# A change to a kernel

A Trainium2 kernel in Tile for eight cores. Each change is traced through the code before it is run; then its result is given, and at the end why.

## The inputs

From the reference program:

~~~python
kernel_name = 'mk_xattn_ffn_d1_seqx_r4_9a0e3e'
~~~

The reference program's inputs, by name, type and shape, before any split over the cores:

~~~text
x: bfloat16 [1, 2048, 256]
ctx_512: bfloat16 [1, 1601, 128]
L0_xattn_Wq: bfloat16 [256, 256]
L0_xattn_Wkv: bfloat16 [512, 128]
L0_xattn_Wo: bfloat16 [256, 256]
L0_ffn_kernel_router_DE: bfloat16 [256, 8]
L0_ffn_kernel_gating_EDF: bfloat16 [8, 256, 512]
L0_ffn_kernel_up_EDF: bfloat16 [8, 256, 512]
L0_ffn_kernel_down_EFD: bfloat16 [8, 512, 256]
~~~

## The kernel

This version passes the check below.

~~~python
import contextlib
import numpy as np
import concourse.bass as bass
from concourse import mybir
from concourse.masks import make_identity
from concourse.kernels.custom_comms.mesh import tile_mesh_allgather_device
F32 = mybir.dt.float32
BF = mybir.dt.bfloat16
ACT = mybir.ActivationFunctionType
ALU = mybir.AluOpType
T = 256
QB = 64
NB = T // QB
S = 1601
NJ = 12
E = 8
FF = 512
def input_shard_spec():
    return {"x": (None, ("core_a", "core_b", "hbm"), None)}
def _consts():
    c = np.zeros((128, 436), np.float32)
    p = np.arange(128)
    c[:, 0] = (p // 16) % 2 == 0
    c[:, 1] = (p // 16) % 2 == 1
    for h in range(8):
        c[:, 2 + h] = p // 16 == h
        c[:, 18 + 8 + h] = p // 16 == h
    for h in range(16):
        c[h, 34 + h % 2] = 1.0
        a = 164 + (h // 2) * 34 + (h % 2) * 17
        c[h, a:a + 17] = 1.0
    c[:, 36:164] = np.eye(128)
    return c
def kernel(tc, ins, outs):
    nc = tc.nc
    x_d = ins["x"][0]
    z_d = ins["ctx_512"][0]
    wq_d, wkv_d, wo_d = ins["L0_xattn_Wq"], ins["L0_xattn_Wkv"], ins["L0_xattn_Wo"]
    wr_d = ins["L0_ffn_kernel_router_DE"]
    wg_d, wu_d, wd_d = (ins["L0_ffn_kernel_gating_EDF"], ins["L0_ffn_kernel_up_EDF"],
                        ins["L0_ffn_kernel_down_EFD"])
    out_d = outs[0][0]
    const_d = nc.inline_tensor(_consts(), name="kconsts")
    with contextlib.ExitStack() as st:
        cp = st.enter_context(tc.sbuf_pool(name="cp", bufs=1))
        wk = st.enter_context(tc.sbuf_pool(name="wk", bufs=2))
        ptp = st.enter_context(tc.sbuf_pool(name="ptp", bufs=8))
        ps_s = st.enter_context(tc.psum_pool(name="ps_s", bufs=2))
        ps_o = st.enter_context(tc.psum_pool(name="ps_o", bufs=2))
        ps_g = st.enter_context(tc.psum_pool(name="ps_g", bufs=2))
        ps_m = ps_g
        ET = mybir.EngineType
        st.enter_context(tc.manual_schedule(engines={ET.PE, ET.Activation, ET.DVE}))
        cst = cp.tile([128, 436], F32, name="cst")
        x_sb = cp.tile([128, 2, 256], BF, name="x_sb")
        z_sb = cp.tile([128, 13, 128], BF, name="z_sb")
        z64 = cp.tile([128, 128], BF, name="z64")
        wkv_sb = cp.tile([128, 4, 128], BF, name="wkv_sb")
        wq_sb = cp.tile([128, 2, 256], BF, name="wq_sb")
        wo_sb = cp.tile([128, 2, 256], BF, name="wo_sb")
        xr = x_d.rearrange("(t p) d -> p t d", p=128)
        wkvr = wkv_d.rearrange("(o p) l -> p o l", p=128)
        nc.sync.dma_start(out=x_sb[:, 0], in_=xr[:, 0])
        nc.scalar.dma_start(out=wkv_sb[:, 0], in_=wkvr[:, 0])
        nc.sync.dma_start(out=z_sb[:, 0:4, :], in_=z_d[0:512, :].rearrange("(j p) l -> p j l", p=128))
        nc.scalar.dma_start(out=wq_sb[:], in_=wq_d.rearrange("(o p) i -> p o i", p=128))
        nc.sync.dma_start(out=cst[:, 0:36], in_=const_d[:, 0:36])
        nc.sync.dma_start(out=z_sb[:, 4:8, :], in_=z_d[512:1024, :].rearrange("(j p) l -> p j l", p=128))
        nc.sync.dma_start(out=wkv_sb[:, 1:4], in_=wkvr[:, 1:4])
        nc.sync.dma_start(out=z_sb[:, 8:12, :], in_=z_d[1024:1536, :].rearrange("(j p) l -> p j l", p=128))
        nc.sync.dma_start(out=x_sb[:, 1], in_=xr[:, 1])
        nc.sync.dma_start(out=z64[0:64, :], in_=z_d[1536:1600, :])
        nc.sync.dma_start(out=z64[64:128, :], in_=z_d[1536:1600, :])
        nc.sync.dma_start(out=z_sb[0:1, 12, :], in_=z_d[1600:1601, :])
        nc.sync.dma_start(out=cst[:, 36:436], in_=const_d[:, 36:436])
        nc.sync.dma_start(out=wo_sb[:], in_=wo_d.rearrange("(o p) i -> p o i", p=128))
        x_res = cp.tile([64, NB, 256], BF, name="x_res")
        nc.sync.dma_start(out=x_res[:], in_=x_d.rearrange("(b p) d -> p b d", p=64))
        wr_b = cp.tile([128, 2, 8], BF, name="wr_b")
        nc.sync.dma_start(out=wr_b[:], in_=wr_d.rearrange("(k p) e -> p k e", p=128))
        wg = cp.tile([128, E, 2, FF], BF, name="wg")
        wu = cp.tile([128, E, 2, FF], BF, name="wu")
        wd = cp.tile([128, E, 4, 256], BF, name="wd")
        for e in range(E):
            nc.sync.dma_start(out=wg[:, e], in_=wg_d[e].rearrange("(k p) f -> p k f", p=128))
            nc.sync.dma_start(out=wu[:, e], in_=wu_d[e].rearrange("(k p) f -> p k f", p=128))
            nc.sync.dma_start(out=wd[:, e], in_=wd_d[e].rearrange("(f p) d -> p f d", p=128))
        zz = cp.tile([128, 512], BF, name="zz")
        nc.vector.memset(zz[:], 0.0)
        def warm(n, w=512):
            dum = ps_g.tile([128, 512], F32, name="dum", tag="g")
            for _ in range(n):
                nc.tensor.matmul(dum[:, 0:w], zz[:, 0:128], zz[:, 0:w])
        warm(5)
        tb = cp.tile([1, 1], F32, name="tb")
        nc.scalar.activation(tb[:], zz[0:1, 0:1], ACT.Exp)
        identb = cp.tile([128, 128], BF, name="identb")
        make_identity(nc, identb[:])
        ident = cst[:, 36:164]
        nhalf = cp.tile([128, 2], F32, name="nhalf")
        nc.gpsimd.memset(nhalf[:], -0.5)
        onesb = cp.tile([64, 128], BF, name="onesb")
        nc.gpsimd.memset(onesb[:], 1.0)
        V = cp.tile([128, NJ, 16, 17], BF, name="V")
        VL = cp.tile([128, 4, 2, 34], BF, name="VL")
        v1r = cp.tile([1, 16, 17], BF, name="v1r")
        def rstd_of(mv, n, w, out):
            ve = wk.tile([128, 2], F32, name="ve")
            nc.vector.tensor_scalar(ve[0:n, 0:w], mv, 1e-5, None, ALU.add)
            nc.gpsimd.tensor_tensor(out, ve[0:n, 0:w], nhalf[0:n, 0:w], ALU.pow)
        vcopy = nc.vector.tensor_copy
        acopy = nc.scalar.copy
        xn = cp.tile([128, 2, 256], BF, name="xn")
        ln = []
        for t in range(2):
            st1 = cp.tile([128, 6], F32, name=f"st1{t}")
            mv1 = cp.tile([128, 2], F32, name=f"mv1{t}")
            rs1 = cp.tile([128, 1], F32, name=f"rs1{t}")
            ln.append((st1, mv1, rs1))
        def ln_a(t):
            st1, mv1, rs1 = ln[t]
            nc.vector.bn_stats(st1[:], x_sb[:, t, :])
            nc.vector.bn_aggr(mv1[:], st1[:])
            rstd_of(mv1[:, 1:2], 128, 1, rs1[:])
        def ln_b(t):
            st1, mv1, rs1 = ln[t]
            nc.vector.tensor_scalar(xn[:, t, :], x_sb[:, t, :], mv1[:, 0:1], rs1[:], ALU.subtract, ALU.mult)
        wkvT = cp.tile([128, 512], BF, name="wkvT")
        wqT = cp.tile([128, 2, 256], BF, name="wqT")
        zT = cp.tile([128, 13 * 128], BF, name="zT")
        zT1 = cp.tile([128, 1], BF, name="zT1")
        KT = [cp.tile([128, 13 * 128], BF, name=f"KT{u}") for u in range(2)]
        K1 = [cp.tile([128, 1], F32, name=f"K1{u}") for u in range(2)]
        xnT = cp.tile([128, 2, 256], BF, name="xnT")
        Qp = [cp.tile([128, 2, T], BF, name=f"Qp{u}") for u in range(2)]
        Qz = [cp.tile([128, 4, 2, 128], BF, name=f"Qz{u}") for u in range(2)]
        for u in range(2):
            nc.gpsimd.memset(Qz[u][:], 0.0)
        def ztrans(c, eng):
            pz = ps_g.tile([128, 512], BF, name="pz", tag="g")
            for i in range(4):
                nc.tensor.transpose(pz[:, i * 128:(i + 1) * 128], z_sb[:, 4 * c + i, :], identb[:])
            eng(zT[:, c * 512:(c + 1) * 512], pz[:])
        def kproj(u, c, eng):
            pk = ps_g.tile([128, 512], F32, name="pk", tag="g")
            nc.tensor.matmul(pk[:], wkvT[:, u * 128:(u + 1) * 128], zT[:, c * 512:(c + 1) * 512])
            eng(KT[u][:, c * 512:(c + 1) * 512], pk[:])
        def vproj(j0, eng):
            pv = ps_g.tile([128, 2, 256], F32, name="pv", tag="g")
            for i in range(2):
                nc.tensor.matmul(pv[:, i, :], zT[:, (j0 + i) * 128:(j0 + i + 1) * 128], wkvT[:, 256:512])
            eng(V[:, j0:j0 + 2, :, 0:16], pv[:].rearrange("p i (h d) -> p i h d", d=16))
        def xtrans(t):
            px = ps_g.tile([128, 2, 128], BF, name="px", tag="g")
            for k in range(2):
                nc.tensor.transpose(px[:, k, :], xn[:, t, k * 128:(k + 1) * 128], identb[:])
            vcopy(xnT[:, :, t * 128:(t + 1) * 128], px[:])
        def qproj(u, t, split):
            ts = slice(t * 128, (t + 1) * 128)
            pqq = ps_g.tile([128, 128], F32, name="pqq", tag="g")
            for k in range(2):
                nc.tensor.matmul(pqq[:], wqT[:, k, u * 128:(u + 1) * 128], xnT[:, k, ts],
                                 start=(k == 0), stop=(k == 1))
            nc.vector.tensor_scalar(Qp[u][:, 0, ts], pqq[:], cst[:, 0:1], None, ALU.mult)
            if split:
                nc.scalar.mul(Qp[u][:, 1, ts], pqq[:], cst[:, 1:2])
            else:
                nc.vector.tensor_scalar(Qp[u][:, 1, ts], pqq[:], cst[:, 1:2], None, ALU.mult)
            if t == 0:
                for g in range(4):
                    rs = slice(32 * g, 32 * g + 32)
                    nc.gpsimd.tensor_copy(Qz[u][rs, g], Qp[u][rs, :, 0:128])
        ln_a(0)
        pw = ps_g.tile([128, 128], BF, name="pw", tag="g")
        nc.tensor.transpose(pw[:], wkv_sb[:, 0, :], identb[:])
        acopy(wkvT[:, 0:128], pw[:])
        warm(1)
        pz = ps_g.tile([128, 512], BF, name="pz0", tag="g")
        for i in range(4):
            nc.tensor.transpose(pz[:, i * 128:(i + 1) * 128], z_sb[:, i, :], identb[:])
        acopy(zT[:, 0:256], pz[:, 0:256])
        ln_b(0)
        vcopy(zT[:, 256:512], pz[:, 256:512])
        pq = ps_g.tile([128, 2, 256], BF, name="pq", tag="g")
        for k in range(2):
            for o in range(2):
                nc.tensor.transpose(pq[:, k, o * 128:(o + 1) * 128], wq_sb[:, o, k * 128:(k + 1) * 128], identb[:])
        vcopy(wqT[:], pq[:])
        xtrans(0)
        pk = ps_g.tile([128, 512], F32, name="pk0", tag="g")
        for i in range(2):
            nc.tensor.matmul(pk[:, 256 * i:256 * i + 256], wkvT[:, 0:128], zT[:, 256 * i:256 * i + 256])
        acopy(KT[0][:, 0:512], pk[:])
        qproj(0, 0, False)
        nc.gpsimd.memset(V[:, :, :, 16:17], 1.0)
        nc.gpsimd.memset(VL[:], 0.0)
        nc.gpsimd.memset(VL[0:64, :, 0, :].rearrange("p g (a c) -> p g a c", a=2)[:, :, :, 16:17], 1.0)
        nc.gpsimd.memset(VL[64:128, :, 1, :].rearrange("p g (a c) -> p g a c", a=2)[:, :, :, 16:17], 1.0)
        nc.gpsimd.memset(v1r[:], 1.0)
        wr = cp.tile([128, 2, 8], F32, name="wr")
        nc.gpsimd.tensor_copy(wr[:], wr_b[:])
        woT = cp.tile([128, 2, 256], BF, name="woT")
        wops = []
        for o in range(2):
            for par in range(2):
                wop = cp.tile([128, 8, 16], BF, name=f"wop{o}{par}")
                nc.gpsimd.tensor_copy(wop[:], wo_sb[:, o, :].rearrange("p (r a d) -> p r a d", a=2, d=16)[:, :, par, :])
                wops.append(wop)
        V1 = cp.tile([16, 272], BF, name="V1")
        P1 = cp.tile([16, NB, 2, QB], BF, name="P1")
        kbs = [cp.tile([128, 16], BF, name=f"kb{u}") for u in range(2)]
        def wkv_rest():
            pw = ps_g.tile([128, 384], BF, name="pwr", tag="g")
            for o in range(3):
                nc.tensor.transpose(pw[:, o * 128:(o + 1) * 128], wkv_sb[:, o + 1, :], identb[:])
            vcopy(wkvT[:, 128:512], pw[:])
        def left_t():
            pz = ps_g.tile([128, 256], BF, name="pz3", tag="g")
            nc.tensor.transpose(pz[:, 0:128], z64[:], identb[:])
            nc.tensor.transpose(pz[:, 128:129], z_sb[0:1, 12, :], identb[0:1, 0:1])
            vcopy(zT[:, 1536:1664], pz[:, 0:128])
            vcopy(zT1[:], pz[:, 128:129])
        def left_k():
            for u in range(2):
                pk = ps_g.tile([128, 65], F32, name="pk3", tag="g")
                nc.tensor.matmul(pk[:, 0:64], wkvT[:, u * 128:(u + 1) * 128], zT[:, 1536:1600])
                nc.tensor.matmul(pk[:, 64:65], wkvT[:, u * 128:(u + 1) * 128], zT1[:])
                vcopy(KT[u][:, 1536:1600], pk[:, 0:64])
                vcopy(K1[u][:], pk[:, 64:65])
                nc.vector.tensor_scalar(kbs[u][:], cst[:, 2 + 16 * u:18 + 16 * u], K1[u][:], None, ALU.mult)
        def left_v():
            pv = ps_g.tile([128, 256], F32, name="pv3", tag="g")
            nc.tensor.matmul(pv[:], zT[:, 1536:1664], wkvT[:, 256:512])
            for u in range(2):
                sl = slice(64 * u, 64 * u + 64)
                for a in range(2):
                    vcopy(VL[sl, :, u, 17 * a:17 * a + 16],
                          pv[sl, 128 * u:128 * u + 128].rearrange("p (g a d) -> p g a d", a=2, d=16)[:, :, a, :])
        def left_v1():
            pv1 = ps_g.tile([1, 256], F32, name="pv1", tag="g")
            nc.tensor.matmul(pv1[:], zT1[:], wkvT[:, 256:512])
            vcopy(v1r[:, :, 0:16], pv1[:].rearrange("p (h d) -> p h d", d=16))
        def left_v1b():
            pv1b = ps_g.tile([16, 272], F32, name="pv1b", tag="g")
            nc.tensor.matmul(pv1b[:], onesb[0:1, 0:16], v1r[:].rearrange("p h d -> p (h d)"))
            nc.vector.tensor_tensor(V1[:], pv1b[:], cst[0:16, 164:436], ALU.mult)
        def wo_t(o):
            pw2 = ps_g.tile([128, 2, 128], BF, name="pw2", tag="g")
            for par in range(2):
                nc.tensor.transpose(pw2[:, par, :], wops[2 * o + par][:].rearrange("p r d -> p (r d)"), identb[:])
            vcopy(woT[:, :, o * 128:(o + 1) * 128], pw2[:])
        p1 = cp.tile([16, T], F32, name="p1")
        def key1_s():
            ps1 = ps_g.tile([16, 256], F32, name="ps1", tag="g")
            n = 0
            for u in range(2):
                for par in range(2):
                    nc.tensor.matmul(ps1[:], kbs[u][:], Qp[u][:, par, :], start=(n == 0), stop=(n == 3))
                    n += 1
            nc.scalar.activation(p1[:], ps1[:], ACT.Exp, scale=0.25)
            for par in range(2):
                nc.vector.tensor_scalar(P1[:, :, par, :], p1[:].rearrange("p (b q) -> p b q", b=NB),
                                        cst[0:16, 34 + par:35 + par], None, ALU.mult)
        def prologue_rest():
            for f in (lambda: ztrans(1, vcopy), wkv_rest, lambda: kproj(0, 1, vcopy), lambda: ztrans(2, vcopy),
                      lambda: kproj(0, 2, vcopy), lambda: vproj(0, vcopy), lambda: vproj(2, vcopy),
                      lambda: qproj(1, 0, False), lambda: kproj(1, 0, vcopy), lambda: vproj(4, vcopy),
                      lambda: vproj(6, vcopy), lambda: kproj(1, 1, vcopy), lambda: vproj(8, vcopy),
                      lambda: vproj(10, vcopy), left_t, lambda: kproj(1, 2, vcopy), lambda: ln_a(1),
                      left_k, lambda: ln_b(1), left_v, left_v1, lambda: xtrans(1), left_v1b,
                      lambda: qproj(0, 1, False), lambda: qproj(1, 1, False), lambda: wo_t(0), lambda: wo_t(1),
                      key1_s):
                f()
                yield
        def chain(b, o_ps, ctx):
            r = wk.tile([128, 8], F32, name="r")
            on = wk.tile([128, 8, 16], F32, name="on")
            for a in range(2):
                sl = slice(64 * a, 64 * a + 64)
                nc.vector.reciprocal(r[sl, :], o_ps[sl, :, 17 * a + 16])
                nc.vector.tensor_tensor(on[sl, :, :], o_ps[sl, :, 17 * a:17 * a + 16],
                                        r[sl, :].unsqueeze(2).to_broadcast([64, 8, 16]), ALU.mult)
            for _ in range(2):
                yield
            pt = ps_m.tile([128, 128], F32, name="pt", tag="g")
            nc.tensor.transpose(pt[:], on[:].rearrange("p r d -> p (r d)"), ident)
            oT = wk.tile([128, 2, 128], BF, name="oT")
            vcopy(oT[:, 0, :], pt[:])
            nc.vector.tensor_tensor(oT[:, 1, :], pt[:], oT[:, 0, :], ALU.subtract)
            for _ in range(2):
                yield
            pw3 = ps_m.tile([64, 256], F32, name="pw3", tag="g")
            n = 0
            for hl in range(2):
                for a in range(2):
                    nc.tensor.matmul(pw3[:], oT[:, hl, 64 * a:64 * a + 64], woT[:, a, :], start=(n == 0), stop=(n == 3))
                    n += 1
            x1 = wk.tile([64, 256], F32, name="x1")
            nc.vector.tensor_tensor(x1[:], pw3[:], x_res[:, b, :], ALU.add)
            st2 = wk.tile([64, 6], F32, name="st2")
            mv2 = wk.tile([64, 2], F32, name="mv2")
            rs2 = wk.tile([64, 1], F32, name="rs2")
            nc.vector.bn_stats(st2[:], x1[:])
            nc.vector.bn_aggr(mv2[:], st2[:])
            rstd_of(mv2[:, 1:2], 64, 1, rs2[:])
            xn2 = wk.tile([64, 256], F32, name="xn2")
            nc.vector.tensor_scalar(xn2[:], x1[:], mv2[:, 0:1], rs2[:], ALU.subtract, ALU.mult)
            for _ in range(4):
                yield
            px2 = ps_m.tile([128, 2, 64], F32, name="px2", tag="g")
            for k in range(2):
                nc.tensor.transpose(px2[:, k, :], xn2[:, k * 128:(k + 1) * 128], cst[0:64, 36:100])
            xT = wk.tile([128, 2, 64], F32, name="xT")
            xTb = wk.tile([128, 2, 64], BF, name="xTb")
            vcopy(xT[:], px2[:])
            vcopy(xTb[:], px2[:])
            for _ in range(2):
                yield
            pr = ps_m.tile([64, 8], F32, name="pr", tag="g")
            for k in range(2):
                nc.tensor.matmul(pr[:], xT[:, k, :], wr[:, k, :], start=(k == 0), stop=(k == 1))
            lg = wk.tile([64, 8], F32, name="lg")
            vcopy(lg[:], pr[:])
            m8 = wk.tile([64, 8], F32, name="m8")
            nc.vector.max(m8[:], lg[:])
            nm = wk.tile([64, 1], F32, name="nm")
            nc.vector.tensor_scalar(nm[:], m8[:, 0:1], -1.0, None, ALU.mult)
            for _ in range(2):
                yield
            pe = wk.tile([64, 8], F32, name="pe")
            sm = wk.tile([64, 1], F32, name="sm")
            nc.scalar.activation(pe[:], lg[:], ACT.Exp, bias=nm[:], accum_out=sm[:])
            rr = wk.tile([64, 1], F32, name="rr")
            nc.vector.reciprocal(rr[:], sm[:])
            for _ in range(2):
                yield
            ep = wk.tile([64, 8], F32, name="ep")
            nc.scalar.activation(ep[:], pe[:], ACT.Exp, scale=rr[:])
            me = wk.tile([64, 8], F32, name="me")
            s2 = wk.tile([64, 1], F32, name="s2")
            nc.vector.scalar_tensor_tensor(me[:], lg[:], m8[:, 1:2], ep[:], ALU.is_ge, ALU.mult, accum_out=s2[:])
            r2 = wk.tile([64, 1], F32, name="r2")
            nc.vector.reciprocal(r2[:], s2[:])
            w = wk.tile([64, 8], BF, name="w")
            nc.vector.tensor_scalar(w[:], me[:], r2[:], 0.5, ALU.mult, ALU.mult)
            wdg = wk.tile([64, 8, 64], BF, name="wdg")
            nc.vector.tensor_tensor(wdg[:], identb[0:64, 0:64].unsqueeze(1).to_broadcast([64, 8, 64]),
                                    w[:].unsqueeze(2).to_broadcast([64, 8, 64]), ALU.mult)
            for _ in range(4):
                yield
            pwb = ps_m.tile([128, 8, 64], F32, name="pwb", tag="g")
            nc.tensor.matmul(pwb[:].rearrange("p e t -> p (e t)"), onesb[:], wdg[:].rearrange("p e t -> p (e t)"))
            xw = wk.tile([128, 2, 8, 64], BF, name="xw")
            for k in range(2):
                nc.vector.tensor_tensor(xw[:, k], pwb[:], xTb[:, k, :].unsqueeze(1).to_broadcast([128, 8, 64]), ALU.mult)
            ctx.update(x1=x1, xTb=xTb, xw=xw)
            for _ in range(2):
                yield
        every = cp.tile([64, NB, 8, 256], BF, name="every")
        def experts(b, ctx):
            x1, xTb, xw = ctx["x1"], ctx["xTb"], ctx["xw"]
            if b + 1 in d_tiles:
                pd, fresh = d_tiles[b + 1], False
            else:
                pd, fresh = ps_o.tile([128, 2, 64], F32, name="pd", tag="o"), True
            prev = None
            def down(e, h):
                for dd in range(2):
                    for f in range(4):
                        nc.tensor.matmul(pd[:, dd, :], wd[:, e, f, dd * 128:(dd + 1) * 128], h[:, f, :],
                                         start=(fresh and e == 0 and f == 0 and dd == 0), stop=(e == E - 1 and f == 3),
                                         skip_group_check=True)
            for e in range(E):
                pg = ps_g.tile([128, 2, 4, 64], F32, name="pg", tag="g")
                for f in range(4):
                    for k in range(2):
                        nc.tensor.matmul(pg[:, 0, f, :], wg[:, e, k, f * 128:(f + 1) * 128], xTb[:, k, :],
                                         start=(k == 0), stop=(k == 1))
                yield
                for f in range(4):
                    for k in range(2):
                        nc.tensor.matmul(pg[:, 1, f, :], wu[:, e, k, f * 128:(f + 1) * 128], xw[:, k, e, :],
                                         start=(k == 0), stop=(k == 1))
                yield
                th = wk.tile([128, 4, 64], F32, name="th")
                nc.scalar.activation(th[:], pg[:, 0], ACT.Tanh, scale=0.5)
                a = wk.tile([128, 4, 64], F32, name="a")
                nc.vector.scalar_tensor_tensor(a[:], th[:], 1.0, pg[:, 0], ALU.add, ALU.mult)
                h = wk.tile([128, 4, 64], BF, name="h")
                nc.vector.tensor_tensor(h[:], a[:], pg[:, 1], ALU.mult)
                if prev is not None:
                    down(*prev)
                prev = (e, h)
                yield
            down(*prev)
            ds = wk.tile([128, 2, 64], F32, name="ds")
            vcopy(ds[:], pd[:, :, :])
            yield
            pf = ps_m.tile([64, 256], F32, name="pf", tag="g")
            for dd in range(2):
                nc.tensor.transpose(pf[:, dd * 128:(dd + 1) * 128], ds[:, dd, :], ident)
            Y = wk.tile([64, 256], BF, name="Y")
            nc.vector.tensor_tensor(Y[:], pf[:], x1[:], ALU.add)
            tile_mesh_allgather_device(tc, every[:, b], Y[:], "R p f -> S p R f",
                                       replica_groups=[list(range(8))])
            nc.sync.dma_start(out=out_d.rearrange("(r b p) d -> b p r d", r=8, p=64)[b], in_=every[:, b])
            yield
        slots = [(b, s) for b in range(NB) for s in range(25)]
        banks = [(k, g) for k in range(25) for g in range(4)]
        tiles = [banks[i:i + 2] for i in range(0, 100, 2)]
        o_tiles = {}
        d_tiles = {}
        left = {b: 100 for b in range(NB)}
        started = set()
        def scores(tl, full=False):
            ps = ps_s.tile([128, 2, 4, 2, 64], F32, name="ps", tag="s")
            for i in range(4):
                for bi, (k, g) in enumerate(tl):
                    b, s = slots[4 * k + i]
                    rows = slice(32 * g, 32 * g + 32)
                    if full and s < 24:
                        u, j = divmod(s, 12)
                        nc.tensor.matmul(ps[:, bi, i], KT[u][:, j * 128:(j + 1) * 128],
                                         Qz[u][:, g, :, b * QB:(b + 1) * QB])
                    elif full:
                        for u in range(2):
                            nc.tensor.matmul(ps[64 * u:64 * u + 64, bi, i], KT[u][:, 1536:1600],
                                             Qz[u][:, g, :, b * QB:(b + 1) * QB], tile_position=(0, 64 * u))
                    elif s < 24:
                        u, j = divmod(s, 12)
                        nc.tensor.matmul(ps[:, bi, i], KT[u][rows, j * 128:(j + 1) * 128],
                                         Qp[u][rows, :, b * QB:(b + 1) * QB], tile_position=(32 * g, 0))
                    else:
                        for u in range(2):
                            nc.tensor.matmul(ps[64 * u:64 * u + 64, bi, i], KT[u][rows, 1536:1600],
                                             Qp[u][rows, :, b * QB:(b + 1) * QB], tile_position=(32 * g, 64 * u))
            pt = ptp.tile([128, 2, 4, 128], BF, name="ptile")
            nc.scalar.activation(pt[:].rearrange("p a b c -> p (a b c)"), ps[:].rearrange("p a b c d -> p (a b c d)"),
                                 ACT.Exp, scale=0.25)
            return pt
        def av(tl, pt):
            done = []
            for bi, (k, g) in enumerate(tl):
                for i in range(4):
                    b, s = slots[4 * k + i]
                    if b not in o_tiles:
                        od = ps_o.tile([128, 400], F32, name="od", tag="o")
                        o_tiles[b] = od[:, 0:272].rearrange("p (r c) -> p r c", c=34)
                        d_tiles[b] = od[:, 272:400].rearrange("p (r c) -> p r c", c=64)
                    o = o_tiles[b]
                    first = b not in started
                    started.add(b)
                    if s < 24:
                        u, j = divmod(s, 12)
                        pr = 4 * u + g
                        nc.tensor.matmul(o[:, pr, :], pt[:, bi, i, :],
                                         V[:, j, 2 * pr:2 * pr + 2, :].rearrange("p a c -> p (a c)"),
                                         start=first, stop=False, skip_group_check=True)
                    else:
                        nc.tensor.matmul(o.rearrange("p (u g) c -> p u g c", u=2)[:, :, g, :], pt[:, bi, i, :],
                                         VL[:, g, :, :], start=False, stop=False, skip_group_check=True)
                    left[b] -= 1
                    if left[b] == 0:
                        nc.tensor.matmul(o.rearrange("p r c -> p (r c)"),
                                         P1[:, b].rearrange("p a q -> p (a q)"),
                                         V1[:], start=False, stop=True, skip_group_check=True)
                        done.append(b)
            return done
        chains = [prologue_rest()]
        ffns = []
        ctxs = []
        def step(q):
            while q:
                try:
                    next(q[0])
                    return
                except StopIteration:
                    q.pop(0)
        def block_done(b):
            ctx = {}
            def go():
                yield from chain(b, o_tiles[b], ctx)
                ffns.append(experts(b, ctx))
            chains.append(go())
        n_t = len(tiles)
        hist = []
        credit = 0.0
        na = 0
        for ti in range(n_t + 2):
            if ti < n_t:
                full = 4 <= ti < 24 and not ffns
                hist.append((tiles[ti], scores(tiles[ti], full)))
            step(chains)
            credit += 2.2
            lag = 5 if ti < 12 else max(2, 5 - (ti - 10) // 2)
            for half in range(2):
                while ffns and credit >= (1.0 if half else 2.0):
                    step(ffns)
                    credit -= 1.0
                if not ffns:
                    credit = 0.0
                if half:
                    break
                while na <= ti - lag:
                    for b in av(*hist[na]):
                        block_done(b)
                    na += 1
                step(chains)
        while chains or ffns:
            step(chains)
            step(ffns)
~~~

## The check

Each version is built for the chip and then run in the instruction-level simulator with its race detector on. The run must end, and the outputs must be finite and agree with the reference within bounds. A version can fail by a data race, a semaphore race, a deadlock, NaN or inf, wrong values, a read of memory that it has not written, or a refusal by the build. The simulator fills memory that was never written with NaN and refuses most reads of bytes that still belong to an earlier tile. Tile gives a tile its slot at its first write; tiles of one tag take their slots in the order in which the code first writes them, while other ready work may be reordered; a deadlock over slots is found when the kernel is built.

## Change 1, to the kernel above

~~~diff
--- before.py
+++ after.py
@@ -46,9 +46,9 @@
         wk = st.enter_context(tc.sbuf_pool(name="wk", bufs=2))
         ptp = st.enter_context(tc.sbuf_pool(name="ptp", bufs=8))
         ps_s = st.enter_context(tc.psum_pool(name="ps_s", bufs=2))
-        ps_o = st.enter_context(tc.psum_pool(name="ps_o", bufs=2))
+        ps_o = st.enter_context(tc.psum_pool(name="ps_o", bufs=1))
         ps_g = st.enter_context(tc.psum_pool(name="ps_g", bufs=2))
-        ps_m = ps_g
+        ps_m = st.enter_context(tc.psum_pool(name="ps_m", bufs=1))
         ET = mybir.EngineType
         st.enter_context(tc.manual_schedule(engines={ET.PE, ET.Activation, ET.DVE}))
         cst = cp.tile([128, 436], F32, name="cst")
@@ -62,12 +62,11 @@
         wkvr = wkv_d.rearrange("(o p) l -> p o l", p=128)
         nc.sync.dma_start(out=x_sb[:, 0], in_=xr[:, 0])
         nc.scalar.dma_start(out=wkv_sb[:, 0], in_=wkvr[:, 0])
-        nc.sync.dma_start(out=z_sb[:, 0:4, :], in_=z_d[0:512, :].rearrange("(j p) l -> p j l", p=128))
+        nc.sync.dma_start(out=z_sb[:, 0:4, :], in_=z_d[0:512, :].rearrange("(p j) l -> p j l", p=128))
         nc.scalar.dma_start(out=wq_sb[:], in_=wq_d.rearrange("(o p) i -> p o i", p=128))
         nc.sync.dma_start(out=cst[:, 0:36], in_=const_d[:, 0:36])
-        nc.sync.dma_start(out=z_sb[:, 4:8, :], in_=z_d[512:1024, :].rearrange("(j p) l -> p j l", p=128))
+        nc.sync.dma_start(out=z_sb[:, 4:12, :], in_=z_d[512:1536, :].rearrange("(p j) l -> p j l", p=128))
         nc.sync.dma_start(out=wkv_sb[:, 1:4], in_=wkvr[:, 1:4])
-        nc.sync.dma_start(out=z_sb[:, 8:12, :], in_=z_d[1024:1536, :].rearrange("(j p) l -> p j l", p=128))
         nc.sync.dma_start(out=x_sb[:, 1], in_=xr[:, 1])
         nc.sync.dma_start(out=z64[0:64, :], in_=z_d[1536:1600, :])
         nc.sync.dma_start(out=z64[64:128, :], in_=z_d[1536:1600, :])
@@ -282,14 +281,14 @@
                                         r[sl, :].unsqueeze(2).to_broadcast([64, 8, 16]), ALU.mult)
             for _ in range(2):
                 yield
-            pt = ps_m.tile([128, 128], F32, name="pt", tag="g")
+            pt = ps_m.tile([128, 128], F32, name="pt", tag="m")
             nc.tensor.transpose(pt[:], on[:].rearrange("p r d -> p (r d)"), ident)
             oT = wk.tile([128, 2, 128], BF, name="oT")
             vcopy(oT[:, 0, :], pt[:])
             nc.vector.tensor_tensor(oT[:, 1, :], pt[:], oT[:, 0, :], ALU.subtract)
             for _ in range(2):
                 yield
-            pw3 = ps_m.tile([64, 256], F32, name="pw3", tag="g")
+            pw3 = ps_m.tile([64, 256], F32, name="pw3", tag="m")
             n = 0
             for hl in range(2):
                 for a in range(2):
@@ -307,7 +306,7 @@
             nc.vector.tensor_scalar(xn2[:], x1[:], mv2[:, 0:1], rs2[:], ALU.subtract, ALU.mult)
             for _ in range(4):
                 yield
-            px2 = ps_m.tile([128, 2, 64], F32, name="px2", tag="g")
+            px2 = ps_m.tile([128, 2, 64], F32, name="px2", tag="m")
             for k in range(2):
                 nc.tensor.transpose(px2[:, k, :], xn2[:, k * 128:(k + 1) * 128], cst[0:64, 36:100])
             xT = wk.tile([128, 2, 64], F32, name="xT")
@@ -316,7 +315,7 @@
             vcopy(xTb[:], px2[:])
             for _ in range(2):
                 yield
-            pr = ps_m.tile([64, 8], F32, name="pr", tag="g")
+            pr = ps_m.tile([64, 8], F32, name="pr", tag="m")
             for k in range(2):
                 nc.tensor.matmul(pr[:], xT[:, k, :], wr[:, k, :], start=(k == 0), stop=(k == 1))
             lg = wk.tile([64, 8], F32, name="lg")
@@ -348,7 +347,7 @@
                                     w[:].unsqueeze(2).to_broadcast([64, 8, 64]), ALU.mult)
             for _ in range(4):
                 yield
-            pwb = ps_m.tile([128, 8, 64], F32, name="pwb", tag="g")
+            pwb = ps_m.tile([128, 8, 64], F32, name="pwb", tag="m")
             nc.tensor.matmul(pwb[:].rearrange("p e t -> p (e t)"), onesb[:], wdg[:].rearrange("p e t -> p (e t)"))
             xw = wk.tile([128, 2, 8, 64], BF, name="xw")
             for k in range(2):
@@ -359,44 +358,66 @@
         every = cp.tile([64, NB, 8, 256], BF, name="every")
         def experts(b, ctx):
             x1, xTb, xw = ctx["x1"], ctx["xTb"], ctx["xw"]
-            if b + 1 in d_tiles:
-                pd, fresh = d_tiles[b + 1], False
+            fresh = b + 2 not in d_tiles
+            if fresh:
+                pd = ps_o.tile([128, 400], F32, name="od", tag="o")[:, 272:400].rearrange("p (r c) -> p r c", c=64)
             else:
-                pd, fresh = ps_o.tile([128, 2, 64], F32, name="pd", tag="o"), True
-            prev = None
-            def down(e, h):
+                pd = d_tiles[b + 2]
+            tail = b >= NB - 2
+            if tail:
+                done = []
+            hs = {}
+            pgs = {}
+            def gate(e):
+                pgs[e] = ps_g.tile([128, 2, 4, 64], F32, name="pg", tag="g")
+                for f in range(4):
+                    for k in range(2):
+                        nc.tensor.matmul(pgs[e][:, 0, f, :], wg[:, e, k, f * 128:(f + 1) * 128], xTb[:, k, :],
+                                         start=(k == 0), stop=(k == 1))
+            def up(e):
+                for f in range(4):
+                    for k in range(2):
+                        nc.tensor.matmul(pgs[e][:, 1, f, :], wu[:, e, k, f * 128:(f + 1) * 128], xw[:, k, e, :],
+                                         start=(k == 0), stop=(k == 1))
+            def tanh(e):
+                th = wk.tile([128, 4, 64], F32, name="th", bufs=3)
+                nc.scalar.activation(th[:], pgs[e][:, 0], ACT.Tanh, scale=0.5)
+                return th
+            def prod(e, th):
+                pg = pgs.pop(e)
+                a = wk.tile([128, 4, 64], F32, name="a")
+                nc.vector.scalar_tensor_tensor(a[:], th[:], 1.0, pg[:, 0], ALU.add, ALU.mult)
+                h = wk.tile([128, 4, 64], BF, name="h", bufs=4)
+                nc.vector.tensor_tensor(h[:], a[:], pg[:, 1], ALU.mult)
+                hs[e] = h
+            def down(e):
+                h = hs.pop(e)
                 for dd in range(2):
                     for f in range(4):
                         nc.tensor.matmul(pd[:, dd, :], wd[:, e, f, dd * 128:(dd + 1) * 128], h[:, f, :],
                                          start=(fresh and e == 0 and f == 0 and dd == 0), stop=(e == E - 1 and f == 3),
                                          skip_group_check=True)
+            th = None
             for e in range(E):
-                pg = ps_g.tile([128, 2, 4, 64], F32, name="pg", tag="g")
-                for f in range(4):
-                    for k in range(2):
-                        nc.tensor.matmul(pg[:, 0, f, :], wg[:, e, k, f * 128:(f + 1) * 128], xTb[:, k, :],
-                                         start=(k == 0), stop=(k == 1))
-                yield
-                for f in range(4):
-                    for k in range(2):
-                        nc.tensor.matmul(pg[:, 1, f, :], wu[:, e, k, f * 128:(f + 1) * 128], xw[:, k, e, :],
-                                         start=(k == 0), stop=(k == 1))
-                yield
-                th = wk.tile([128, 4, 64], F32, name="th")
-                nc.scalar.activation(th[:], pg[:, 0], ACT.Tanh, scale=0.5)
-                a = wk.tile([128, 4, 64], F32, name="a")
-                nc.vector.scalar_tensor_tensor(a[:], th[:], 1.0, pg[:, 0], ALU.add, ALU.mult)
-                h = wk.tile([128, 4, 64], BF, name="h")
-                nc.vector.tensor_tensor(h[:], a[:], pg[:, 1], ALU.mult)
-                if prev is not None:
-                    down(*prev)
-                prev = (e, h)
-                yield
-            down(*prev)
+                gate(e)
+                yield
+                if th is not None:
+                    prod(e - 1, th)
+                up(e)
+                th = tanh(e)
+                yield
+                if e >= 2:
+                    down(e - 2)
+                yield
+            prod(E - 1, th)
+            down(E - 2)
+            yield
+            down(E - 1)
             ds = wk.tile([128, 2, 64], F32, name="ds")
-            vcopy(ds[:], pd[:, :, :])
+            vcopy(ds[:], pd)
             yield
-            pf = ps_m.tile([64, 256], F32, name="pf", tag="g")
+            yield
+            pf = ps_m.tile([64, 256], F32, name="pf", tag="m")
             for dd in range(2):
                 nc.tensor.transpose(pf[:, dd * 128:(dd + 1) * 128], ds[:, dd, :], ident)
             Y = wk.tile([64, 256], BF, name="Y")
@@ -468,6 +489,7 @@
             return done
         chains = [prologue_rest()]
         ffns = []
+        active = []
         ctxs = []
         def step(q):
             while q:
@@ -486,26 +508,39 @@
         hist = []
         credit = 0.0
         na = 0
+        nfr = 0
         for ti in range(n_t + 2):
             if ti < n_t:
-                full = 4 <= ti < 24 and not ffns
+                full = 14 <= ti < 24 and not active
                 hist.append((tiles[ti], scores(tiles[ti], full)))
             step(chains)
             credit += 2.2
             lag = 5 if ti < 12 else max(2, 5 - (ti - 10) // 2)
             for half in range(2):
-                while ffns and credit >= (1.0 if half else 2.0):
-                    step(ffns)
+                while active and credit >= (1.0 if half else 2.0):
+                    step(active)
                     credit -= 1.0
-                if not ffns:
+                if not active:
                     credit = 0.0
                 if half:
                     break
                 while na <= ti - lag:
+                    nb = slots[4 * hist[na][0][-1][0] + 3][0]
+                    if nb not in d_tiles and nb >= 3:
+                        while active:
+                            step(active)
                     for b in av(*hist[na]):
                         block_done(b)
                     na += 1
+                    if ffns and not active and nfr + 2 in d_tiles:
+                        nfr += 1
+                        active.append(ffns.pop(0))
                 step(chains)
-        while chains or ffns:
+        active += ffns
+        ffns.clear()
+        while chains or active or ffns:
             step(chains)
-            step(ffns)
+            active += ffns
+            ffns.clear()
+            step(active)
+            step(active)
~~~

### Trace

1. Hunks in order.
 - Pools: `ps_o` goes from 2 buffers to 1; `ps_m` becomes its own PSUM pool with one buffer.
 - Loads: `z_sb[:, 0:4]` takes rows as `(p j)`; one DMA fills `z_sb[:, 4:12]` as `(p j)` from rows 512 to 1535; the old 8:12 load goes.
 - `chain`: `pt`, `pw3`, `px2`, `pr`, `pwb` move to tag "m".
 - `experts`: `pd` is `d_tiles[b + 2]` or columns 272:400 of a fresh `od`; the body splits into `gate`, `up`, `tanh`, `prod`, `down`; `th` gets 3 buffers, `h` 4; `pf` takes tag "m".
 - Main loop: `active`, `nfr`, a drain of `active` when `nb >= 3`, and `full` starting at 14; the closing loop moves `ffns` into `active`.

2. PSUM space. `ps` is [128, 2, 4, 2, 64] F32: 1024 values, 4096 bytes, 2 banks; two buffers take 4. `ps_o` takes 1 (`od` is 400 x 4 = 1600 bytes, padded to a bank), `ps_g` 2, `ps_m` 1. The sum is 8, and the Trainium skill gives 8 banks of 2 KiB per partition. It fits exactly. SBUF growth is one `th` (1024 bytes) and two `h` (512 each), about 2 KiB, which is small.

3. Loads. Does the new key order mix K and V? `z_sb[p, j]` now holds row 4p + j for j 0..3 and row 512 + 8p + (j - 4) for 4..11. `ztrans` makes `zT` from it; `kproj` and `vproj` both read `zT` at the same column ranges. Softmax sums over keys, so a permutation applied to both alike cancels. Columns 0..1535 are still all filled: 4 x 128 + 8 x 128. The removed DMA's bytes are written by the wider one. The leftover rows 1536..1600 are untouched.

4. Tag "m" with one slot. In `chain`, `pt` is read by `vcopy` and the subtract before the first write of `pw3`; `pw3` is read by the add before `px2`; `px2` by two copies before `pr`; `pr` by `vcopy(lg...)` before `pwb`; `pwb` by the two multiplies into `xw`. Every reader is traced before the next write. `pf` is read by the add into `Y` in the same step that writes it. A `pf` falling between two chain steps also has its reader traced at once. No cycle arises in this tag.

5. Tag "g" in `experts`. For e = 0: `gate(0)`, `up(0)`, `tanh(0)`. For e = 1: `gate(1)` takes the second slot, then `prod(0)` reads the first for the last time. At e = 2 `gate(2)` writes after `prod(0)` was traced. Two slots suffice for the experts themselves. `h`: `down(e - 2)` runs after `prod(e - 1)`, so two or three live, against 4.

6. Tag "o" with one slot. Which tiles are first written, and when? `av` creates `od` when `b not in o_tiles` and writes it by the next matmul. One slot means `od` of block 1 needs every access of block 0's `od` to be finished. `slots` holds 25 entries per block, in groups of four by k. Block 0 is slots 0..24; k = 6 covers slots 24, 25, 26, 27. So i = 0 of k = 6 is block 0 with s = 24, while i = 1..3 are block 1.

7. Running `av` at that boundary. `tiles[12]` is banks[24:26] = (6, 0), (6, 1). The loop is `for bi` outside, `for i` inside. First (6, 0): i = 0 writes block 0 through `VL`; `left[0]` drops from 4 to 3, since four banks g = 0..3 of k = 6 each hold one block-0 slot. Then i = 1 gives b = 1, not in `o_tiles`: a new `od` with tag "o" and a matmul with `start=first` into it. Only afterwards come (6, 1) i = 0, then (6, 2) and (6, 3) in `tiles[13]`, each writing block 0. The closing matmul `P1[:, b]` against `V1` is issued at `left[0] == 0`, in (6, 3).

8. Could the later block-0 matmuls be moved ahead? `st.enter_context(tc.manual_schedule(engines={ET.PE, ET.Activation, ET.DVE}))` keeps PE in the written order, and the Trainium skill says matmuls start and complete in program order. So PE meets block 1's first matmul, which needs the sole slot; the slot frees only after block 0's remaining matmuls, which stand behind it on PE, and after `chain(0)`'s `reciprocal` and multiplies on DVE, which need those matmuls. That is a cycle. It does not depend on timing.

9. Does the new drain line close it? `nb = slots[4 * hist[na][0][-1][0] + 3][0]` gives slot 27, block 1 for `tiles[12]`; `nb >= 3` is false, so nothing happens. Even where it is true (k = 18, slots 72..75, slot 75 being block 3), it drains only experts work and leaves block 2's remaining s = 22..24 matmuls behind block 3's first. At k = 12 slots 48, 49 are block 1 and 50, 51 block 2, the same shape. With the earlier `bufs=2` the two blocks lived side by side; now nothing does that.

10. Remaining places. In the main loop `active` starts only when `nfr + 2 in d_tiles`, so `experts(0)` finds `d_tiles[2]` and `experts(1)` `d_tiles[3]`. `experts(2)` and `experts(3)` are fresh, with `start` at e = 0, f = 0, dd = 0; the dd = 1 columns then find clear bits and overwrite. For the borrowed `pd`, the attention's first `start` cleared the whole bank's bits, so columns 272:400 are overwritten by their first matmul. `full` below 24 keeps k at 11 or less, slots up to 47, blocks 0 and 1, which lie within `Qz`'s 128 columns. `pd` is an access pattern in both branches, so `vcopy(ds[:], pd)` has matching shapes.

11. Weighing. Space, load order, expert ordering and bank flags close. The single "o" slot does not: block 1's first write at (6, 0), i = 1 precedes block 0's last three slots and closing matmul on an engine with fixed order. The slot cycle is certain on every schedule and is found while building, before any value is computed. The forecast is a deadlock over the `ps_o` slot.

Verdict before the run: it deadlocks (chance of passing: 4 in 100).

### Result

The version deadlocked.

~~~text
concourse.bass_interp.DeadlockException: Deadlock detected!
Tile od_683 (needed by I-684, InstMatmult from kernel.py::477) is waiting for a slot of tag 'o' of pool 'ps_o' (bufs=1); all of that tag's slots are held by od_392.
If the tiles on a line above must be live at the same time, raise bufs= for their tag or give some of them another tag.
Core 0, ins I-685, InstMatmult from kernel.py::477 deadlocked waiting for instruction I-684, InstMatmult from kernel.py::477 to start in instruction I-685
Core 0, ins I-686, InstMatmult from kernel.py::477 deadlocked waiting for instruction I-685, InstMatmult from kernel.py::477 to start in instruction I-686
Core 0, ins I-687, InstMatmult from kernel.py::481 deadlocked waiting for instruction I-686, InstMatmult from kernel.py::477 to start in instruction I-687
Core 0, ins I-688, InstMatmult from kernel.py::477 deadlocked waiting for instruction I-687, InstMatmult from kernel.py::481 to start in instruction I-688
Core 0, ins I-692, InstMatmult from kernel.py::444 deadlocked waiting for instruction I-690, InstMatmult from kernels/tile_own_0
~~~

## Trying a fix

Steps 7 and 8 found it: `od_683`, needed by I-684 (InstMatmult, line 477), is block 1's accumulator; `od_392`, holding the only 'o' slot of `ps_o` (bufs=1), is block 0's. With one slot and PE in the written order, a repair must trace each block's matmuls, and here also traces the `chain` reads, before the next block's first write.

~~~diff
--- before.py
+++ after.py
@@ -460,9 +460,16 @@
                                  ACT.Exp, scale=0.25)
             return pt
+        held = []
         def av(tl, pt):
             done = []
-            for bi, (k, g) in enumerate(tl):
-                for i in range(4):
-                    b, s = slots[4 * k + i]
+            cur = min(b for b in left if left[b])
+            todo = held + [(pt, bi, k, g, i) for bi, (k, g) in enumerate(tl) for i in range(4)]
+            held.clear()
+            for item in todo:
+                pt, bi, k, g, i = item
+                b, s = slots[4 * k + i]
+                if b != cur:
+                    held.append(item)
+                else:
                     if b not in o_tiles:
                         od = ps_o.tile([128, 400], F32, name="od", tag="o")
@@ -504,5 +511,7 @@
                 yield from chain(b, o_tiles[b], ctx)
                 ffns.append(experts(b, ctx))
-            chains.append(go())
+            gen = go()
+            next(gen)
+            chains.append(gen)
         n_t = len(tiles)
         hist = []
~~~

Tiles 12, 24 and 36 and their successors hold the next block's entries until the old block is closed and `chain` has read it, so one slot suffices. The held tiles stay within eight `ptile` buffers. The new risk is `x1` with two buffers: `experts(1)` starts later. By count its `Y` comes in the second closing iteration, `chain(3)` writes `x1` in the third, which is tight but ordered. Chance of passing: 82 in 100.

The patched version passed the check.

The patched version builds and passes; it was not run on a chip. The patch cures the slot cycle with `ps_o` at one buffer. It gives up feeding the next block's accumulator while the old one is open, even for the tile that closes it. `next(gen)` was not tested alone: "must trace" is shown for the matmuls on PE, not for the `chain` reads on DVE. No further place needs mending.

## Why change 1 failed

The deciding rule is fixed order against slot release: a write that waits for a tile's slot may not stand, on an engine with fixed order, before the work that ends that tile's use. It comes from `manual_schedule` in the code and from the message. Before the change `ps_o` had two buffers, so two neighbouring blocks could be live at a hand-over.

On a chip. The build stops while the instructions are being ordered, so no program exists and nothing reaches a chip.

The trace in hindsight. The forecast was right. Step 7 decided it, with step 8 supplying the fixed PE order. Step 9 rightly found that the `nb >= 3` drain does not help, for slots 27 and 75 recount to blocks 1 and 3.

The result of change 1 settles the slot cycle only. The load reorder, tag "m" and the borrowed `pd` of steps 3, 4 and 10 were not run to an end in that version. The patched version keeps those lines as they stand and passed in the simulator, as a whole.

To carry over. When a tile tag's buffers drop under a fixed engine order, check at each hand-over that every access on that engine to the tile whose slot is reused is issued before the new tile's first write, and that no access to it on another engine depends on work behind that write, especially where groups (here four slots) do not divide the block (25).
